# A change to a kernel

A Trainium2 kernel in Tile for eight cores. Each change is traced through the code before it is run; then its result is given, and at the end why.

## The inputs

From the reference program:

~~~python
kernel_name = 'mk_sandwich_d2_jaxref_r4_243eb2'
~~~

The reference program's inputs, by name, type and shape, before any split over the cores:

~~~text
L0_attn_hidden_states: bfloat16 [2, 1024, 512]
L0_attn_Wq: bfloat16 [512, 512]
L0_attn_Wk: bfloat16 [512, 512]
L0_attn_Wv: bfloat16 [512, 512]
L0_attn_Wo: bfloat16 [512, 512]
L0_ffn_w_gate: bfloat16 [2048, 512]
L0_ffn_w_up: bfloat16 [2048, 512]
L0_ffn_w_down: bfloat16 [512, 2048]
L1_attn_q_a_w: bfloat16 [384, 512]
L1_attn_q_a_ln_w: bfloat16 [384]
L1_attn_q_b_w: bfloat16 [3072, 384]
L1_attn_kv_a_w: bfloat16 [192, 512]
L1_attn_kv_a_ln_w: bfloat16 [128]
L1_attn_kv_b_w: bfloat16 [4096, 128]
L1_attn_o_w: bfloat16 [512, 2048]
L1_ffn_w_gate_up: bfloat16 [4096, 512]
L1_ffn_w_proj: bfloat16 [512, 2048]
~~~

## The kernel

This version passes the check below.

~~~python
import math
import ml_dtypes
import numpy as np
import concourse.bass as bass
from concourse import mybir
BF = mybir.dt.bfloat16
F32 = mybir.dt.float32
I32 = mybir.dt.int32
ALU = mybir.AluOpType
ACTF = mybir.ActivationFunctionType
AX = mybir.AxisListType
ALL8 = ("core_a", "core_b", "hbm")
GROUPS = [list(range(8))]
def input_shard_spec():
    return {
        "L0_ffn_w_gate": (ALL8, None),
        "L0_ffn_w_up": (ALL8, None),
        "L0_ffn_w_down": (None, ALL8),
        "L1_attn_q_b_w": (ALL8, None),
        "L1_attn_kv_b_w": (ALL8, None),
        "L1_attn_o_w": (None, ALL8),
        "L1_ffn_w_gate_up": (ALL8, None),
        "L1_ffn_w_proj": (None, ALL8),
    }
def _bf(a):
    return np.ascontiguousarray(a, dtype=np.float32).astype(ml_dtypes.bfloat16)
def _rope(dim):
    inv = 1.0 / 10000.0 ** (np.arange(0, dim, 2, dtype=np.float32) / dim)
    fr = np.outer(np.arange(1024, dtype=np.float32), inv)
    emb = np.concatenate([fr, fr], -1)
    return np.cos(emb), np.sin(emb)
def _rot_lhsT(dim):
    m = np.zeros((128, 128), np.float32)
    for p in range(128):
        d, base = p % dim, p - p % dim
        if d < dim // 2:
            m[base + d + dim // 2, p] = -1.0
        else:
            m[base + d - dim // 2, p] = 1.0
    return m
def _own_tokens(c):
    return np.array([128 * k + 16 * c + r for k in range(8) for r in range(16)])
def _tables():
    p = np.arange(128)
    c0, s0 = _rope(32)
    t0 = np.zeros((8, 128, 2, 128), np.float32)
    for c in range(8):
        tok = 128 * c + np.arange(128)
        t0[c, :, 0, :] = c0[tok][:, p % 32].T
        t0[c, :, 1, :] = s0[tok][:, p % 32].T
    c1, s1 = _rope(64)
    t1 = np.zeros((8, 128, 2 * 256 + 2 * 64 + 16), np.float32)
    for c in range(8):
        tok = _own_tokens(c)
        ct, st = c1[tok][:, p % 64].T, s1[tok][:, p % 64].T
        t1[c, :, 0:128], t1[c, :, 128:256] = ct, ct
        t1[c, :, 256:384], t1[c, :, 384:512] = st, st
        t1[c, :, 512:576] = c1[tok]
        sn = s1[tok].copy()
        sn[:, :32] *= -1.0
        t1[c, :, 576:640] = sn
        t1[c, :, 640:656] = -30000.0 * (p[:, None] > (16 * c + np.arange(16))[None, :])
    tri = -30000.0 * (p[:, None] > p[None, :])
    const = np.concatenate([np.eye(128), _rot_lhsT(32), _rot_lhsT(64), tri], axis=1)
    return _bf(t0), _bf(t1), _bf(const)
def kernel(tc, ins, outs):
    from contextlib import ExitStack
    nc = tc.nc
    with ExitStack() as es:
        E = mybir.EngineType
        es.enter_context(tc.manual_schedule(engines={E.PE, E.Activation, E.DVE, E.Pool, E.SP}))
        _body(tc, nc, ins, outs[0], es)
def _body(tc, nc, ins, out, es):
    from contextlib import ExitStack
    x_in = ins["L0_attn_hidden_states"]
    t0_np, t1_np, const_np = _tables()
    t0_d = nc.inline_tensor(t0_np, name="rope0")
    t1_d = nc.inline_tensor(t1_np, name="rope1")
    const_d = nc.inline_tensor(const_np, name="consts")
    V, A, P, T = nc.vector, nc.scalar, nc.gpsimd, nc.tensor
    top = es.enter_context(tc.sbuf_pool(name="top", bufs=1))
    st = es.enter_context(tc.sbuf_pool(name="st", bufs=2))
    pp = es.enter_context(tc.psum_pool(name="pp", bufs=2))
    def tl(shape, dt, name, pool=None):
        return (pool or top).tile(shape, dt, name=name)
    def psA(shape, dt=F32):
        return pp.tile(shape, dt, name="psA", tag="A")
    def psB(shape, dt=F32):
        return pp.tile(shape, dt, name="psB", tag="B")
    def psF(shape, dt=F32):
        return pp.tile(shape, dt, name="psF", tag="F")
    ffp = [tl([128, 8, 512], BF, "ff%d" % i) for i in range(6)]
    qabs = [tl([128, 8, 512], BF, "qabs%d" % h) for h in range(2)]
    qpe = tl([128, 8, 384], BF, "qpe")
    ckv_b = [tl([128, 8, 2, 128], BF, "ckv%d" % b) for b in range(2)]
    xres = [tl([128, 512], F32, "xres%d" % b) for b in range(2)]
    const = tl([128, 512], BF, "const")
    ident, rot32, rot64, tri = (const[:, i * 128:(i + 1) * 128] for i in range(4))
    t1 = tl([128, 656], BF, "t1")
    ones = tl([128, 128], BF, "ones")
    aT = tl([128, 4, 576], BF, "aT")
    q_send = [tl([128, 384], BF, "q_send%d" % h) for h in range(2)]
    qpe_send = tl([128, 384], BF, "qpe_send")
    wov_send = [tl([128, 512], BF, "wov_send%d" % h) for h in range(2)]
    ckv_send = [tl([128, 2, 128], BF, "ckv_send%d" % b) for b in range(2)]
    lnw = tl([128, 4], BF, "lnw")
    lnwf = tl([128, 4], F32, "lnwf")
    warm = tl([128, 512], BF, "warm")
    l0 = ExitStack()
    L0 = l0.enter_context(tc.sbuf_pool(name="L0", bufs=1))
    xbf = tl([128, 2, 512], BF, "xbf", L0)
    t0 = tl([128, 2, 128], BF, "t0", L0)
    q_all = tl([128, 8, 128], BF, "q_all", L0)
    k_all = tl([128, 8, 128], BF, "k_all", L0)
    v_all = tl([128, 8, 128], BF, "v_all", L0)
    vpad = [tl([128, 8, 128], BF, "vpad%d" % u, L0) for u in range(4)]
    at_send = tl([128, 8, 128], BF, "at_send", L0)
    at_all = tl([128, 8, 128], BF, "at_all", L0)
    f0_send = [tl([128, 512], BF, "f0_send%d" % i, L0) for i in range(6)]
    nat_f1 = tl([128, 3072], BF, "nat_f1")
    l0a = ExitStack()
    L0a = l0a.enter_context(tc.sbuf_pool(name="L0a", bufs=1))
    nat_w = {n: tl([128, 4, 512], BF, "nat_" + n, L0a) for n in "kqv"}
    wT = {n: tl([128, 4, 512], BF, "wT_" + n, L0a) for n in "kqv"}
    x0 = tl([128, 2, 512], BF, "x0", L0a)
    qk_send = {n: tl([128, 8, 128], BF, n + "_send", L0a) for n in "kq"}
    v_send = tl([128, 8, 128], BF, "v_send", L0a)
    nat_g = tl([128, 2, 512], BF, "nat_g", L0a)
    nat_u = tl([128, 2, 512], BF, "nat_u", L0a)
    nat_d = tl([128, 4, 256], BF, "nat_d", L0a)
    pid = nc.sync.partition_id()
    SP, AQ = nc.sync.dma_start, nc.scalar.dma_start
    wv = {n: ins["L0_attn_W" + n].rearrange("(a p) h -> p a h", p=128) for n in "kqvo"}
    xv = x_in.rearrange("b (c p) h -> c p b h", c=8)
    AQ(out=nat_w["k"][:], in_=wv["k"])
    AQ(out=const[:], in_=const_d[:, :])
    SP(out=x0[:], in_=xv[bass.ds(pid, 1)].rearrange("o p b h -> (o p) b h"))
    SP(out=nat_w["q"][:], in_=wv["q"])
    SP(out=t0[:], in_=t0_d[bass.ds(pid, 1)].rearrange("o p a t -> (o p) a t"))
    SP(out=nat_w["v"][:], in_=wv["v"])
    SP(out=nat_g[:], in_=ins["L0_ffn_w_gate"].rearrange("(a p) h -> p a h", p=128))
    SP(out=nat_u[:], in_=ins["L0_ffn_w_up"].rearrange("(a p) h -> p a h", p=128))
    SP(out=nat_d[:], in_=ins["L0_ffn_w_down"].rearrange("(a p) h -> p a h", p=128))
    V.memset(warm[:], 0.0)
    scr = st.tile([128, 8], F32, name="scr")
    A.activation(out=scr[:, 0:1], in_=warm[:, 0:1], func=ACTF.Exp)
    wps = psB([128, 512])
    for _ in range(14):
        T.matmul(wps[:], lhsT=warm[:, 0:128], rhs=warm[:], start=True, stop=True)
    mhalf = tl([128, 2], F32, "mhalf")
    P.memset(mhalf[:], -0.5)
    sel = tl([128, 2, 2], BF, "sel")
    P.memset(sel[:], 0.0)
    for b in range(2):
        for h in range(2):
            p_ = 64 - 64 * b + 32 * h
            P.memset(sel[p_:p_ + 1, b, h:h + 1], 1.0)
    P.memset(ones[:], 1.0)
    def rstd_of(var, eps, scale=1.0, n=1):
        r = st.tile([128, 2 * n], F32, name="rstd%d" % n, bufs=4)
        v, y = r[:, 0:n], r[:, n:2 * n]
        if isinstance(eps, float):
            P.tensor_scalar(out=v, in0=var, scalar1=scale, scalar2=eps, op0=ALU.mult, op1=ALU.add)
        else:
            P.tensor_tensor(out=v, in0=var, in1=eps, op=ALU.add)
        P.tensor_tensor(out=y, in0=v, in1=mhalf[:, 0:n], op=ALU.pow)
        return y
    def stats(src, mv):
        s = st.tile([128, 6], F32, name="bns", bufs=4)
        V.bn_stats(out=s[:], in_=src)
        V.bn_aggr(out=mv, in_=s[:])
    def ln_stats(src, eps=1e-5):
        mv = st.tile([128, 2], F32, name="mv", bufs=4)
        stats(src, mv[:])
        return mv[:, 0:1], rstd_of(mv[:, 1:2], eps)
    def ln_apply(dst, src, m, r):
        V.tensor_scalar(out=dst, in0=src, scalar1=m, scalar2=r, op0=ALU.subtract, op1=ALU.mult)
    def residual(b, psum, src, dst, fix=A):
        m, r = ln_stats(psum)
        yield
        V.scalar_tensor_tensor(out=dst, in0=psum, scalar=r, in1=src, op0=ALU.mult, op1=ALU.add)
        m2, r2 = ln_stats(dst)
        yield
        xn_b[b] = st.tile([128, 512], BF, name="xn")
        ln_apply(xn_b[b][:], dst, m2, r2)
        yield
        mr = st.tile([128, 1], F32, name="mr")
        if fix is A:
            V.tensor_scalar(out=mr[:], in0=m, scalar1=r, scalar2=-1.0, op0=ALU.mult, op1=ALU.mult)
            A.activation(out=dst, in_=dst, func=ACTF.Identity, bias=mr[:])
        else:
            P.tensor_tensor(out=mr[:], in0=m, in1=r, op=ALU.mult)
            P.tensor_scalar(out=dst, in0=dst, scalar1=mr[:], scalar2=None, op0=ALU.subtract)
    chains = []
    def tick(n=1):
        for _ in range(n):
            if chains:
                try:
                    next(chains[0])
                except StopIteration:
                    chains.pop(0)
    wo_y, xn_b, xT_b = {}, {}, {}
    def transp(xn, name, eng=None):
        xT = st.tile([128, 4, 128], BF, name=name)
        ps = psF([128, 4, 128], BF)
        for kt in range(4):
            T.transpose(out=ps[:, kt, :], in_=xn[:, kt * 128:(kt + 1) * 128], identity=ident)
        cp(eng or A, xT[:], ps[:])
        return xT
    def cp(eng, dst, src):
        if eng is A:
            A.copy(out=dst, in_=src)
        else:
            eng.tensor_copy(out=dst, in_=src)
    cc1_cm = tc.collective(
        replica_groups=GROUPS,
        shared_outs=[k_all[:], q_all[:], v_all[:], at_all[:]] + [t[:] for t in ffp] + [qabs[0][:, :, 0:384], qabs[1][:, :, 0:384], qpe[:]] + [t[:] for t in ckv_b],
        sems=16)
    cc1 = cc1_cm.__enter__()
    def bcast(cc, i, dst, src, a2a=False):
        if a2a:
            cc.remote_dma_broadcast_einops(dst, src, remote_sem=cc.sems[i], rearrange="R p S f -> S p R f")
        else:
            cc.remote_dma_broadcast_einops(dst, src, remote_sem=cc.sems[i], repeat="R p f -> S p R f")
        cc.wait_inc(cc.sems[i], 16, acquire=[dst])
    def w_transpose(n, engs):
        for hf in range(2):
            ps = psF([128, 4, 2, 128], BF)
            for a in range(2):
                for kt in range(4):
                    T.transpose(out=ps[:, kt, a, :], in_=nat_w[n][:, 2 * hf + a, kt * 128:(kt + 1) * 128], identity=ident)
            cp(engs[hf], wT[n][:, :, hf * 256:hf * 256 + 256].rearrange("p k (a f) -> p k a f", a=2), ps[:])
    w_transpose("k", (A, A))
    mv0 = st.tile([128, 2, 2], F32, name="mv0")
    for b in range(2):
        stats(x0[:, b, :], mv0[:, b, :])
    r0 = rstd_of(mv0[:, :, 1], 1e-5, 1.0, 2)
    xT0 = []
    xn0 = [st.tile([128, 512], BF, name="xn") for b in range(2)]
    for b in range(2):
        ln_apply(xn0[b][:], x0[:, b, :], mv0[:, b, 0:1], r0[:, b:b + 1])
    for _ in range(6):
        T.matmul(wps[:], lhsT=warm[:, 0:128], rhs=warm[:], start=True, stop=True)
    for b in range(2):
        xT0.append(transp(xn0[b], "xT", V))
    for u in range(4):
        P.memset(vpad[u][:], 0.0)
        c = (64 if u < 2 else 0) + 32 * (u % 2)
        P.memset(vpad[u][:, :, c:c + 32], 1.0)
    def qk_mm(n):
        ps = psA([128, 8, 128])
        for S in range(8):
            for kt in range(4):
                for b in range(2):
                    T.matmul(ps[64 * b:64 * b + 64, S, :], lhsT=wT[n][:, kt, S * 64:S * 64 + 64],
                             rhs=xT0[b][:, kt, :], start=kt == 0, stop=kt == 3)
        return ps
    def qk_ab(ps):
        ab = []
        for hf in range(2):
            raw = st.tile([128, 4, 128], BF, name="qk_raw", tag="qk_raw")
            cp(A, raw[:], ps[:, 4 * hf:4 * hf + 4, :])
            t = st.tile([128, 2, 4, 128], BF, name="qk_ab", tag="w2a", bufs=4)
            for i in range(2):
                V.tensor_tensor(out=t[:, i], in0=raw[:], in1=t0[:, i:i + 1, :].to_broadcast([128, 4, 128]), op=ALU.mult)
            ab.append(t)
        return ab
    def qk_rope(n, ab):
        for hf in range(2):
            ps2 = psB([128, 4, 128])
            for i, m in enumerate((ident, rot32)):
                T.matmul(ps2[:], lhsT=m, rhs=ab[hf][:, i], start=i == 0, stop=i == 1)
            cp(V if hf else A, qk_send[n][:, 4 * hf:4 * hf + 4, :], ps2[:])
    def v_proj(b):
        ps = psB([128, 512])
        for kt in range(4):
            T.matmul(ps[:], lhsT=xT0[b][:, kt, :], rhs=wT["v"][:, kt, :], start=kt == 0, stop=kt == 3)
        cp(A if b else V, v_send[:, :, b * 64:b * 64 + 64], ps[:].rearrange("p (s f) -> p s f", s=8))
    pk = qk_mm("k")
    w_transpose("q", (A, V))
    abk = qk_ab(pk)
    pq = qk_mm("q")
    w_transpose("v", (V, V))
    abq = qk_ab(pq)
    qk_rope("k", abk)
    bcast(cc1, 0, k_all[:], qk_send["k"][:], a2a=True)
    qk_rope("q", abq)
    bcast(cc1, 1, q_all[:], qk_send["q"][:], a2a=True)
    for b in range(2):
        v_proj(b)
    bcast(cc1, 2, v_all[:], v_send[:], a2a=True)
    for a in range(2):
        ps = psF([128, 2, 4, 128], BF)
        for i, w in enumerate((nat_g, nat_u)):
            for kt in range(4):
                T.transpose(out=ps[:, i, kt, :], in_=w[:, a, kt * 128:(kt + 1) * 128], identity=ident)
        for i in range(2):
            cp(A if i else V, f0_send[2 * a + i][:].rearrange("p (k f) -> p k f", k=4), ps[:, i])
    ps = psF([128, 2, 4, 128], BF)
    for i in range(2):
        for a in range(4):
            T.transpose(out=ps[:, i, a, :], in_=nat_d[:, a, i * 128:(i + 1) * 128], identity=ident)
    for i in range(2):
        cp(A if i else V, f0_send[4 + i][:].rearrange("p (k f) -> p k f", k=4), ps[:, i])
    for i in range(4):
        bcast(cc1, 3 + i, ffp[i][:], f0_send[i][:])
    l0a.close()
    L0b = l0.enter_context(tc.sbuf_pool(name="L0b", bufs=1, reuse_waits="tile"))
    kpad = [tl([128, 1024], BF, "kpad%d" % u, L0b) for u in range(4)]
    nat_w["o"] = tl([128, 4, 512], BF, "nat_o4", L0b)
    wo2 = tl([128, 4, 512], BF, "wo2", L0b)
    cat = [tl([128, 4, 128], BF, "cat%d" % b, L0b) for b in range(2)]
    nat_qb = tl([128, 2, 384], BF, "nat_qb", L0b)
    nat_qp = tl([128, 384], BF, "nat_qp", L0b)
    nat_kb = tl([128, 4, 128], BF, "nat_kb", L0b)
    nat_o = tl([128, 4, 256], BF, "nat_o", L0b)
    nat_qa = tl([128, 4, 512], BF, "nat_qa", L0b)
    nat_kva = tl([64, 512], BF, "nat_kva", L0b)
    for u in range(4):
        (V if u < 2 else P).memset(kpad[u][:], 0.0)
    SP(out=nat_w["o"][:], in_=wv["o"])
    SP(out=lnw[:, 0:3], in_=ins["L1_attn_q_a_ln_w"].rearrange("(a p) -> p a", p=128))
    SP(out=lnw[:, 3:4], in_=ins["L1_attn_kv_a_ln_w"].rearrange("(a p) -> p a", p=128))
    xs = x_in.rearrange("b (k c r) h -> c b k r h", k=8, c=8)
    for b in range(2):
        SP(out=xbf[:, b, :], in_=xs[bass.ds(pid, 1), b].rearrange("o k r h -> (o k) r h"))
    qb = ins["L1_attn_q_b_w"].rearrange("(h d) f -> d h f", h=2)
    SP(out=nat_qb[:], in_=qb[0:128])
    for h in range(2):
        SP(out=nat_qp[64 * h:64 * h + 64, :], in_=ins["L1_attn_q_b_w"][192 * h + 128:192 * h + 192, :])
    SP(out=nat_kb[:], in_=ins["L1_attn_kv_b_w"].rearrange("(a p) f -> p a f", p=128))
    SP(out=nat_qa[:, 0:3, :], in_=ins["L1_attn_q_a_w"].rearrange("(a p) f -> p a f", p=128))
    SP(out=nat_qa[:, 3, :], in_=ins["L1_attn_kv_a_w"][0:128, :])
    SP(out=nat_kva[:], in_=ins["L1_attn_kv_a_w"][128:192, :])
    SP(out=nat_o[:], in_=ins["L1_attn_o_w"].rearrange("(a p) f -> p a f", p=128))
    SP(out=t1[:], in_=t1_d[bass.ds(pid, 1)].rearrange("o p f -> (o p) f"))
    SP(out=nat_f1[:, 0:2048].rearrange("p (a h) -> p a h", a=4), in_=ins["L1_ffn_w_gate_up"].rearrange("(a p) h -> p a h", p=128))
    SP(out=nat_f1[:, 2048:3072].rearrange("p (a h) -> p a h", a=4), in_=ins["L1_ffn_w_proj"].rearrange("(a p) h -> p a h", p=128))
    defer = []
    def late(eng, dst, src):
        if eng is A:
            defer.append(lambda: cp(eng, dst, src))
        else:
            cp(eng, dst, src)
    def flush():
        while defer:
            defer.pop(0)()
    def side_wo(q):
        ps = psF([128, 2, 4, 128], BF)
        for i in range(2):
            for a in range(4):
                T.transpose(out=ps[:, i, a, :], in_=nat_w["o"][:, a, 256 * q + 128 * i:256 * q + 128 * i + 128], identity=ident)
        late(V, wo2[:, 2 * q:2 * q + 2, :].rearrange("p r (a f) -> p r a f", a=4), ps[:])
    def side_qa(a):
        ps = psF([128, 4, 128], BF)
        for kt in range(4):
            T.transpose(out=ps[:, kt, :], in_=nat_qa[:, a, kt * 128:(kt + 1) * 128], identity=ident)
        late(V, aT[:, :, a * 128:(a + 1) * 128], ps[:])
    def side_kva():
        ps = psF([128, 4, 64], BF)
        for kt in range(4):
            T.transpose(out=ps[:, kt, :], in_=nat_kva[:, kt * 128:(kt + 1) * 128], identity=ident[0:64, 0:64])
        late(V, aT[:, :, 512:576], ps[:])
    def side_qp():
        ps = psF([128, 3, 128], BF)
        for kt in range(3):
            T.transpose(out=ps[:, kt, :], in_=nat_qp[:, kt * 128:(kt + 1) * 128], identity=ident)
        V.tensor_tensor(out=qpe_send[:].rearrange("p (k f) -> p k f", k=3), in0=ps[:],
                        in1=lnwf[:, 0:3].unsqueeze(2).to_broadcast([128, 3, 128]), op=ALU.mult)
    def side_qabs(h):
        ps = psF([128, 3, 128])
        for kt in range(3):
            T.matmul(ps[:, kt, :], lhsT=nat_qb[:, h, kt * 128:(kt + 1) * 128], rhs=nat_kb[:, 2 * h, :], start=True, stop=True)
        V.tensor_tensor(out=q_send[h][:].rearrange("p (k f) -> p k f", k=3), in0=ps[:],
                     in1=lnwf[:, 0:3].unsqueeze(2).to_broadcast([128, 3, 128]), op=ALU.mult)
    oT = {}
    def side_oT(h):
        ps = psF([128, 4, 128], BF)
        for a in range(4):
            T.transpose(out=ps[:, a, :], in_=nat_o[:, a, h * 128:(h + 1) * 128], identity=ident)
        oT[h] = st.tile([128, 4, 128], BF, name="oT")
        late(V, oT[h][:], ps[:])
    def side_wov(h):
        ps = psF([128, 512])
        T.matmul(ps[:], lhsT=nat_kb[:, 2 * h + 1, :], rhs=oT[h][:], start=True, stop=True)
        V.tensor_scalar(out=wov_send[h][:], in0=ps[:], scalar1=lnwf[:, 3:4], scalar2=None, op0=ALU.mult)
    qsum = tl([128, 48], F32, "qsum")
    qscl = tl([128, 3, 48], BF, "qscl")
    def quant_sum(i):
        V.tensor_reduce(out=qsum[:, 8 * i:8 * i + 8], in_=nat_f1[:, 512 * i:512 * i + 512].rearrange("p (g e) -> p g e", e=64),
                        axis=AX.X, op=ALU.add, apply_absolute_value=True)
    def quant_scale():
        V.tensor_scalar(out=qscl[:, 0], in0=qsum[:], scalar1=1.0 / 64.0, scalar2=1e-8, op0=ALU.mult, op1=ALU.max)
        for k, f in ((1, 0.5), (2, -0.5)):
            V.tensor_scalar(out=qscl[:, k], in0=qscl[:, 0], scalar1=f, scalar2=None, op0=ALU.mult)
    def quant(i):
        g3 = nat_f1[:, 512 * i:512 * i + 512].rearrange("p (g e) -> p g e", e=64)
        qa = st.tile([128, 2, 8, 64], BF, name="qq", tag="w2a", bufs=4)
        bc = lambda k: qscl[:, k, 8 * i:8 * i + 8].unsqueeze(2).to_broadcast([128, 8, 64])
        V.tensor_tensor(out=qa[:, 0], in0=g3, in1=bc(1), op=ALU.is_gt)
        V.tensor_tensor(out=qa[:, 1], in0=g3, in1=bc(2), op=ALU.is_lt)
        P.tensor_tensor(out=qa[:, 0], in0=qa[:, 0], in1=qa[:, 1], op=ALU.subtract)
        P.tensor_tensor(out=g3, in0=qa[:, 0], in1=bc(0), op=ALU.mult)
    def f1_tr(i):
        ps = psF([128, 4, 128], BF)
        for kt in range(4):
            if i < 4:
                src = nat_f1[:, i * 512 + kt * 128:i * 512 + kt * 128 + 128]
            else:
                src = nat_f1[:, 2048 + kt * 256 + (i - 4) * 128:2048 + kt * 256 + (i - 4) * 128 + 128]
            T.transpose(out=ps[:, kt, :], in_=src, identity=ident)
        cp(V, f1_send[i][:].rearrange("p (k f) -> p k f", k=4), ps[:])
    side = []
    def fill(n=1):
        for _ in range(n):
            if side:
                side.pop(0)()
    sc0 = 1.0 / math.sqrt(32.0)
    def kv_pad(u):
        V.tensor_copy(out=kpad[u][32 * u:32 * u + 32, :].rearrange("p (r f) -> p r f", r=8), in_=k_all[32 * u:32 * u + 32, :, :])
        c = (0 if u < 2 else 64) + 32 * (u % 2)
        V.tensor_copy(out=vpad[u][:, :, c:c + 32], in_=v_all[:, :, 32 * u:32 * u + 32])
    for u in range(2):
        kv_pad(u)
    wps = psB([128, 512])
    for _ in range(9):
        T.matmul(wps[:], lhsT=warm[:, 0:128], rhs=warm[:], start=True, stop=True)
    chunks = {(0, 512, 1024): ((0,), (1,), (2,), (3,), (4,), (5, 7), (6,)), (0, 0, 512): ((0,), (1, 3), (2,)),
              (1, 512, 1024): ((0,), (1,), (2,), (3,), (4,), (5, 7), (6,)), (1, 256, 512): ((0, 1), (2, 3)), (1, 0, 256): ((0, 1),)}
    steps = []
    for (b, lo, hi), groups in chunks.items():
        for g in groups:
            pieces, off = [], 0
            for j in g:
                q0 = max(lo, 128 * j)
                pieces.append((j, q0, off, hi - q0))
                off += hi - q0
            steps.append((b, lo, hi, pieces, off, g is groups[0], g is groups[-1]))
    s_t, p_t, o_t = {}, {}, {}
    def qk0(i):
        b, lo, hi, pieces, _, _, _ = steps[i]
        s_t[i] = psA([128, 2, 512])
        for h in range(2):
            for j, q0, off, w in pieces:
                T.matmul(s_t[i][:, h, off:off + w], lhsT=kpad[2 * b + h][:, j * 128:(j + 1) * 128],
                         rhs=q_all[:, q0 // 128:hi // 128, :], start=True, stop=128 * j < lo)
                if 128 * j >= lo:
                    T.matmul(s_t[i][:, h, off:off + 128], lhsT=ident, rhs=tri, start=False, stop=True)
    def exp0(i):
        n = steps[i][4]
        p_t[i] = st.tile([128, 2, 512], BF, name="pT", tag="pT", bufs=3)
        A.activation(out=p_t[i][:, :, 0:n], in_=s_t[i][:, :, 0:n], func=ACTF.Exp, scale=sc0)
    def pv0(i):
        b, lo, hi, pieces, _, first, last = steps[i]
        if first:
            o_t[b, lo] = psB([128, 512])
        for k, (j, q0, off, w) in enumerate(pieces):
            for h in range(2):
                T.matmul(o_t[b, lo][:, q0 - lo:hi - lo], lhsT=vpad[2 * b + h][:, j, :], rhs=p_t[i][:, h, off:off + w],
                         start=(first and k == 0 and h == 0), stop=(last and k == len(pieces) - 1 and h == 1))
    o_sb, lrep = {}, {}
    def norm_a(b, lo, hi):
        o_sb[b, lo] = st.tile([128, 512], BF, name="o_sb", tag="w2a", bufs=4)
        late(A, o_sb[b, lo][:, 0:hi - lo], o_t[b, lo][:, 0:hi - lo])
    def norm_b(b, lo, hi):
        n = (hi - lo) // 128
        ps = psF([128, 8])
        for k in range(n):
            T.matmul(ps[:, 2 * k:2 * k + 2], lhsT=o_sb[b, lo][:, 128 * k:128 * k + 128], rhs=sel[:, b, :], start=True, stop=True)
        r = st.tile([128, 8], F32, name="l_r")
        V.reciprocal(out=r[:, 0:2 * n], in_=ps[:, 0:2 * n])
        lrep[b, lo] = st.tile([128, 4, 2, 2, 32], BF, name="lrep", tag="qk_raw")
        for d in range(2):
            V.tensor_copy(out=lrep[b, lo][:, 0:n, d], in_=r[:, 0:2 * n].rearrange("p (k h) -> p k h", h=2).unsqueeze(3).to_broadcast([128, n, 2, 32]))
    def norm_c(b, lo, hi):
        n = (hi - lo) // 128
        n0 = 64 * b
        ps = psF([128, 4, 128])
        for k in range(n):
            T.matmul(ps[:, k, :], lhsT=lrep[b, lo][:, k].rearrange("p d h f -> p (d h f)"), rhs=ident, start=True, stop=True)
        g = lo // 128
        V.tensor_tensor(out=at_send[n0:n0 + 64, :, 16 * g:16 * (g + n)].rearrange("p c (k r) -> p k c r", k=n),
                        in0=o_sb[b, lo][n0:n0 + 64, 0:hi - lo].rearrange("p (k c r) -> p k c r", k=n, c=8),
                        in1=ps[n0:n0 + 64, 0:n].rearrange("p k (c r) -> p k c r", c=8), op=ALU.mult)
    def wo_mm(b):
        av = at_all[64 * b:64 * b + 64].rearrange("p (m s) f -> p s m f", s=2)
        for d in range(2):
            V.tensor_copy(out=cat[b][64 * d:64 * d + 64], in_=av[:, d])
        wo_y[b] = psF([128, 512])
        for m in range(4):
            T.matmul(wo_y[b][:], lhsT=cat[b][:, m, :], rhs=wo2[:, m, :], start=m == 0, stop=m == 3)
        chains.append(residual(b, wo_y[b][:], xbf[:, b, :], xres[b][:], A if b else P))
    def send_at(b):
        bcast(cc1, 9 + b, at_all[64 * b:64 * b + 64], at_send[64 * b:64 * b + 64], a2a=True)
    side += [lambda q=q: side_wo(q) for q in range(2)] + [side_qp]
    side += [lambda h=h: side_qabs(h) for h in range(2)]
    side += [side_kva] + [lambda a=a: side_qa(a) for a in (3, 0, 1, 2)]
    side += [lambda h=h: side_oT(h) for h in range(2)] + [lambda h=h: side_wov(h) for h in range(2)]
    assert len(side) <= 15
    qk0(0)
    qk0(1)
    todo = {2: lambda: kv_pad(2), 3: lambda: kv_pad(3), 15: lambda: wo_mm(0)}
    V.tensor_copy(out=lnwf[:], in_=lnw[:])
    nrm = []
    for i, (b, lo, hi, pieces, _, first, last) in enumerate(steps):
        exp0(i)
        flush()
        if i + 2 < len(steps):
            qk0(i + 2)
        if nrm:
            nrm.pop(0)()
        elif i in todo:
            todo[i]()
        elif i > 3 and len(side) > 4:
            fill()
        pv0(i)
        if i >= 15:
            tick()
        if i == 12:
            send_at(0)
            for k in range(4, 6):
                bcast(cc1, 3 + k, ffp[k][:], f0_send[k][:])
        if last:
            norm_a(b, lo, hi)
            nrm += [lambda: None, lambda b=b, lo=lo, hi=hi: norm_b(b, lo, hi), lambda b=b, lo=lo, hi=hi: norm_c(b, lo, hi)]
            if lo == 0:
                nrm.pop(-3)
    flush()
    tick(9)
    while len(nrm) > 1:
        nrm.pop(0)()
    xT_b[0] = transp(xn_b[0], "xT", A)
    rest = side[:]
    side.clear()
    hT = {}
    def gu_steps(b, gw, uw):
        def step(g):
            ps = psA([128, 2, 4, 128])
            for i, w in enumerate((gw, uw)):
                for e in range(4):
                    for kt in range(4):
                        T.matmul(ps[:, i, e, :], lhsT=w(g, e, kt), rhs=xT_b[b][:, kt, :], start=kt == 0, stop=kt == 3)
            sg = st.tile([128, 4, 128], BF, name="sg", tag="sg", bufs=2)
            A.activation(out=sg[:], in_=ps[:, 0], func=ACTF.Silu)
            hT[b, g] = st.tile([128, 4, 128], BF, name="hT%d" % g)
            V.tensor_tensor(out=hT[b, g][:], in0=sg[:], in1=ps[:, 1], op=ALU.mult)
        return step
    def gu(b, gw, uw, post=None):
        f = gu_steps(b, gw, uw)
        for g in range(4):
            f(g)
            if post:
                post(b, g)
            tick()
            fill()
    def down(b, dw):
        y = psB([128, 512])
        for g in range(4):
            for e in range(4):
                T.matmul(y[:], lhsT=hT[b, g][:, e, :], rhs=dw(g, e), start=g + e == 0, stop=g + e == 6)
        return y
    f0g = lambda g, e, kt: ffp[2 * (g // 2)][:, 4 * (g % 2) + e, kt * 128:kt * 128 + 128]
    f0u = lambda g, e, kt: ffp[2 * (g // 2) + 1][:, 4 * (g % 2) + e, kt * 128:kt * 128 + 128]
    f0d = lambda g, e: ffp[4 + g // 2][:, 4 * (g % 2) + e, :]
    qaT, ql, qr, kn_b, qn_b = {}, {}, {}, {}, {}
    f = gu_steps(0, f0g, f0u)
    for g in range(4):
        f(g)
        if g == 0:
            nrm.pop(0)()
            send_at(1)
    while len(rest) > 2:
        rest.pop(0)()
    flush()
    wo_mm(1)
    tick()
    tick()
    tick()
    y0 = down(0, f0d)
    tick(9)
    while rest:
        rest.pop(0)()
    flush()
    for h in range(2):
        bcast(cc1, 11 + h, qabs[h][:, :, 0:384], q_send[h][:])
    bcast(cc1, 13, qpe[:], qpe_send[:])
    chains.append(residual(0, y0[:], xres[0][:], xres[0][:]))
    xT_b[1] = transp(xn_b[1], "xT", A)
    tick()
    l0.close()
    L1 = es.enter_context(tc.sbuf_pool(name="L1", bufs=1, reuse_waits="tile"))
    wov = [tl([128, 8, 512], BF, "wov%d" % h, L1) for h in range(2)]
    for b in range(2):
        qaT[b] = tl([128, 3, 128], BF, "qaT%d" % b, L1)
        ql[b] = tl([128, 16, 128], BF, "ql%d" % b, L1)
        qr[b] = tl([128, 8, 128], BF, "qr%d" % b, L1)
    kc = [tl([128, 1024], BF, "kc%d" % b, L1) for b in range(2)]
    kp = [[tl([128, 1024], BF, "kp%d%d" % (b, g), L1) for g in range(2)] for b in range(2)]
    f1_send = [tl([128, 512], BF, "f1_send%d" % i, L1) for i in range(6)]
    ckn = [tl([128, 8, 128], BF, "ckn%d" % b, L1) for b in range(2)]
    latn = [tl([128, 16, 128], BF, "latn%d" % b, L1) for b in range(2)]
    yout = [tl([128, 512], BF, "yout%d" % b, L1) for b in range(2)]
    y_all = qabs
    side += [lambda i=i: quant_sum(i) for i in range(6)]
    P_ms = [lambda b=b, g=g: P.memset(kp[b][g][64 - 64 * g:128 - 64 * g, :], 0.0) for b in range(2) for g in range(2)]
    gu(1, f0g, f0u, lambda b, g: P_ms[g]())
    tick(9)
    def kv_pre(b, pool=None):
        pk = (pool or psA)([128, 192])
        for kt in range(4):
            T.matmul(pk[:], lhsT=xT_b[b][:, kt, :], rhs=aT[:, kt, 384:576], start=kt == 0, stop=kt == 3)
        return pk
    def q_pre(b, pool=None):
        pq = (pool or psA)([128, 384])
        for kt in range(4):
            T.matmul(pq[:], lhsT=xT_b[b][:, kt, :], rhs=aT[:, kt, 0:384], start=kt == 0, stop=kt == 3)
        return pq
    def kv_norm(b, pk):
        sq = st.tile([128, 384], F32, name="sq", tag="w2a", bufs=4)
        ss = st.tile([128, 1], F32, name="ss")
        A.activation(out=sq[:, 0:128], in_=pk[:, 0:128], func=ACTF.Square, accum_out=ss[:])
        kp = st.tile([128, 2, 64], F32, name="kpr")
        V.tensor_tensor(out=kp[:, 0], in0=pk[:, 128:192], in1=t1[:, 512:576], op=ALU.mult)
        V.tensor_tensor(out=kp[:, 1, 0:32], in0=pk[:, 160:192], in1=t1[:, 576:608], op=ALU.mult)
        V.tensor_tensor(out=kp[:, 1, 32:64], in0=pk[:, 128:160], in1=t1[:, 608:640], op=ALU.mult)
        kn = st.tile([128, 256], BF, name="kn")
        V.tensor_tensor(out=kn[:, 128:256].rearrange("p (d f) -> p d f", d=2), in0=kp[:, 0:1].to_broadcast([128, 2, 64]),
                        in1=kp[:, 1:2].to_broadcast([128, 2, 64]), op=ALU.add)
        r1 = rstd_of(ss[:], 1e-6, 1.0 / 128.0)
        V.tensor_scalar(out=kn[:, 0:128], in0=pk[:, 0:128], scalar1=r1, scalar2=None, op0=ALU.mult)
        kn_b[b] = kn
    def q_norm(b, pq):
        sq = st.tile([128, 384], F32, name="sq", tag="w2a", bufs=4)
        ss = st.tile([128, 1], F32, name="ss")
        A.activation(out=sq[:], in_=pq[:], func=ACTF.Square, accum_out=ss[:])
        r2 = rstd_of(ss[:], 1e-6, 1.0 / 384.0)
        qn = st.tile([128, 384], BF, name="qn")
        V.tensor_scalar(out=qn[:], in0=pq[:], scalar1=r2, scalar2=None, op0=ALU.mult)
        qn_b[b] = qn
    def kv_send(b):
        ps = psF([128, 2, 128], BF)
        for i in range(2):
            T.transpose(out=ps[:, i, :], in_=kn_b[b][:, i * 128:(i + 1) * 128], identity=ident)
        A.copy(out=ckv_send[b][:], in_=ps[:])
        bcast(cc1, 14 + b, ckv_b[b][:].rearrange("p r a f -> p r (a f)"), ckv_send[b][:].rearrange("p a f -> p (a f)"))
    def q_T(b):
        ps = psF([128, 3, 128], BF)
        for i in range(3):
            T.transpose(out=ps[:, i, :], in_=qn_b[b][:, i * 128:(i + 1) * 128], identity=ident)
        A.copy(out=qaT[b][:], in_=ps[:])
    def q_lat(b, g):
        ps = psA([128, 8, 128])
        for e in range(8):
            h = 8 * g + e
            for kt in range(3):
                T.matmul(ps[:, e, :], lhsT=qabs[h % 2][:, h // 2, kt * 128:kt * 128 + 128], rhs=qaT[b][:, kt, :], start=kt == 0, stop=kt == 2)
        A.activation(out=ql[b][:, 8 * g:8 * g + 4, :], in_=ps[:, 0:4], func=ACTF.Copy, scale=lnwf[:, 3:4])
        V.tensor_scalar(out=ql[b][:, 8 * g + 4:8 * g + 8, :], in0=ps[:, 4:8], scalar1=lnwf[:, 3:4], scalar2=None, op0=ALU.mult)
    qab = {}
    def q_pe(b, g, pool=None):
        ps = (pool or psB)([128, 4, 128])
        for e in range(4):
            for kt in range(3):
                T.matmul(ps[:, e, :], lhsT=qpe[:, 4 * g + e, kt * 128:kt * 128 + 128], rhs=qaT[b][:, kt, :], start=kt == 0, stop=kt == 2)
        qab[b, g] = ab = st.tile([128, 2, 4, 128], BF, name="qp_ab")
        def out():
            for d in range(2):
                V.tensor_tensor(out=ab[:, d], in0=ps[:], in1=t1[:, 256 * d:256 * d + 128].unsqueeze(1).to_broadcast([128, 4, 128]), op=ALU.mult)
        out()
    def q_rope(b, g, pool=None):
        ps2 = (pool or psA)([128, 4, 128])
        for d, m in enumerate((ident, rot64)):
            T.matmul(ps2[:], lhsT=m, rhs=qab[b, g][:, d], start=d == 0, stop=d == 1)
        if pool:
            late(V, qr[b][:, 4 * g:4 * g + 4, :], ps2[:])
        else:
            A.copy(out=qr[b][:, 4 * g:4 * g + 4, :], in_=ps2[:])
    def k_sort(b):
        src = ckv_b[b][:].rearrange("p r a (k t) -> p a k r t", k=8)
        kk = lambda t: t.rearrange("p (k r t) -> p k r t", k=8, r=8)
        V.tensor_copy(out=kk(kc[b][:]), in_=src[:, 0])
        V.tensor_copy(out=kk(kp[b][0][0:64]), in_=src[0:64, 1])
        cp(A if b == 0 else P, kk(kp[b][1][64:128]), src[64:128, 1])
    def k_nat(b):
        ps = psF([128, 8, 128], BF)
        for j in range(8):
            T.transpose(out=ps[:, j, :], in_=kc[b][:, 128 * j:128 * j + 128], identity=ident)
        V.tensor_copy(out=ckn[b][:], in_=ps[:])
    xT_b[0] = transp(xn_b[0], "xT", A)
    pk = kv_pre(0)
    kv_norm(0, pk)
    pq = q_pre(0)
    q_norm(0, pq)
    A.activation(out=scr[:, 1:2], in_=warm[:, 0:1], func=ACTF.Exp)
    y1 = down(1, f0d)
    fill(10)
    kv_send(0)
    q_T(0)
    chains.append(residual(1, y1[:], xres[1][:], xres[1][:]))
    tick()
    for g in range(2):
        q_pe(0, g)
        tick()
        q_lat(0, g)
        tick()
    tick(9)
    xT_b[1] = transp(xn_b[1], "xT", A)
    pk = kv_pre(1, psB)
    kv_norm(1, pk)
    pq = q_pre(1, psB)
    q_norm(1, pq)
    for g in range(2):
        q_rope(0, g)
    kv_send(1)
    cc1_cm.__exit__(None, None, None)
    cc2_cm = tc.collective(replica_groups=GROUPS, shared_outs=[t[:] for t in wov] + [t[:] for t in ffp], sems=8)
    cc2 = cc2_cm.__enter__()
    for h in range(2):
        bcast(cc2, h, wov[h][:], wov_send[h][:])
    sc1 = 192.0 ** -0.5
    packs = tuple((j,) for j in range(8))
    steps1 = [(b, hf, n) for b in range(2) for hf in range(2) for n in range(8)]
    s1, p1, lat, acc, rl = {}, {}, {}, {}, {}
    def pieces1(n):
        off, res = 0, []
        for j in packs[n]:
            res.append((j, 16 * j, off, 128 - 16 * j))
            off += 128 - 16 * j
        return res
    def qk1(i):
        b, hf, n = steps1[i]
        s1[i] = psA([128, 2, 4, 128])
        for j, q0, off, w in pieces1(n):
            kt_ = lambda a: (kc[b], kp[b][0], kp[b][1])[a][:, 128 * j:128 * j + 128]
            for g in range(2):
                qlv = ql[b][:, 8 * hf:8 * hf + 8, q0:128].rearrange("p (m s) f -> p s m f", s=2)[:, g]
                T.matmul(s1[i][:, g, :, off:off + w], lhsT=kt_(0), rhs=qlv, start=True, stop=False)
                T.matmul(s1[i][:, g, :, off:off + 16], lhsT=ident, rhs=t1[:, 640:656].unsqueeze(1).to_broadcast([128, 4, 16]), start=False, stop=False)
                T.matmul(s1[i][:, g, :, off:off + w], lhsT=kt_(1 + g), rhs=qr[b][:, 4 * hf:4 * hf + 4, q0:128], start=False, stop=True)
    def exp1(i):
        b, hf, n = steps1[i]
        _, _, off, w = pieces1(n)[-1]
        if n == 0:
            acc[b, hf] = st.tile([128, 8, 128], BF, name="acc", tag="w2a", bufs=4)
            p = acc[b, hf]
        else:
            p = st.tile([128, 8, 128], BF, name="pT1", tag="pT", bufs=3)
        p1[i] = p
        A.activation(out=p[:, :, 0:off + w], in_=s1[i][:, :, :, 0:off + w].rearrange("p g m f -> p (g m) f"), func=ACTF.Exp, scale=sc1)
    def pv1(i):
        b, hf, n = steps1[i]
        if n == 0:
            lat[b, hf] = [psB([128, 4, 128]) for _ in range(2)]
        for j, q0, off, w in pieces1(n):
            for g in range(2):
                T.matmul(lat[b, hf][g][:, :, q0:128], lhsT=ckn[b][:, j, :], rhs=p1[i][:, 4 * g:4 * g + 4, off:off + w], start=j == 0, stop=j == 7)
        if n:
            a = acc[b, hf]
            for j, q0, off, w in pieces1(n):
                V.tensor_tensor(out=a[:, :, q0:128], in0=a[:, :, q0:128], in1=p1[i][:, :, off:off + w], op=ALU.add)
    lsb = {}
    def lat_out(b, hf):
        t = st.tile([128, 2, 4, 128], BF, name="latsb", tag="w2a", bufs=4)
        late(A, t[:, 0], lat[b, hf][0][:])
        V.tensor_copy(out=t[:, 1], in_=lat[b, hf][1][:])
        lsb[b, hf] = t
    def l_sum(b, hf):
        ps = psF([128, 8])
        for i in range(8):
            T.matmul(ps[:, i:i + 1], lhsT=acc[b, hf][:, i, :], rhs=ones[:, 0:1], start=True, stop=True)
        r = st.tile([128, 8], F32, name="rl")
        V.reciprocal(out=r[:], in_=ps[:])
        rb = st.tile([128, 8], BF, name="rlb")
        V.tensor_copy(out=rb[:], in_=r[:])
        rl[b, hf] = rb
    def l_bc(b, hf, g):
        ps = psF([128, 4, 128])
        for m in range(4):
            i = 4 * g + m
            T.matmul(ps[:, m, :], lhsT=rl[b, hf][:, i:i + 1].to_broadcast([128, 128]), rhs=ident, start=True, stop=True)
        V.tensor_tensor(out=latn[b][:, 8 * hf:8 * hf + 8, :].rearrange("p (m s) f -> p s m f", s=2)[:, g],
                        in0=lsb[b, hf][:, g], in1=ps[:], op=ALU.mult)
    y_o = {}
    def o_proj(b):
        y_o[b] = psF([128, 512])
        for h in range(16):
            T.matmul(y_o[b][:], lhsT=latn[b][:, h, :], rhs=wov[h % 2][:, h // 2, :], start=h == 0, stop=h == 15)
    side.clear()
    def q_lat1(g):
        ps = psF([128, 4, 128])
        for e in range(4):
            h = 4 * g + e
            for kt in range(3):
                T.matmul(ps[:, e, :], lhsT=qabs[h % 2][:, h // 2, kt * 128:kt * 128 + 128], rhs=qaT[1][:, kt, :], start=kt == 0, stop=kt == 2)
        V.tensor_scalar(out=ql[1][:, 4 * g:4 * g + 4, :], in0=ps[:], scalar1=lnwf[:, 3:4], scalar2=None, op0=ALU.mult)
    side += [lambda: q_T(1)]
    for g in range(2):
        side += [lambda g=g: q_pe(1, g, psF), lambda g=g: q_lat1(2 * g), lambda g=g: q_lat1(2 * g + 1), lambda g=g: q_rope(1, g, psF)]
    k_sort(0)
    k_nat(0)
    quant_scale()
    qk1(0)
    qk1(1)
    qsteps, tsteps = [1, 5, 9, 12, 17, 20], [7, 11, 15, 19, 23, 25]
    for i, (b, hf, n) in enumerate(steps1):
        exp1(i)
        flush()
        if i + 2 < len(steps1):
            qk1(i + 2)
        if i > 0 and i % 2 == 0:
            fill()
        pv1(i)
        if i in qsteps:
            quant(qsteps.index(i))
        if i in tsteps:
            t = tsteps.index(i)
            f1_tr(t)
            bcast(cc2, 2 + t, ffp[t][:], f1_send[t][:])
        if i == 26:
            cc2_cm.__exit__(None, None, None)
            cc3_cm = tc.collective(replica_groups=GROUPS, shared_outs=[t[:] for t in y_all], sems=2)
            cc3 = cc3_cm.__enter__()
        if i == 4:
            k_sort(1)
        if i == 6:
            k_nat(1)
        if n == 7:
            lat_out(b, hf)
        pb, ph = ((b, 0) if hf else (b - 1, 1))
        if pb >= 0:
            if n == 0:
                l_sum(pb, ph)
            if n in (1, 2):
                l_bc(pb, ph, n - 1)
        if (b, hf, n) == (1, 0, 4):
            o_proj(0)
            chains.append(residual(0, y_o[0][:], xres[0][:], xres[0][:], P))
        if n < 6:
            tick()
        if (b, hf, n) == (1, 1, 5):
            xT_b[0] = transp(xn_b[0], "xT")
    flush()
    f1g = lambda g, e, kt: ffp[g][:, e, kt * 128:kt * 128 + 128]
    f1u = lambda g, e, kt: ffp[g][:, 4 + e, kt * 128:kt * 128 + 128]
    f1d = lambda g, e: ffp[4 + g % 2][:, (4 * e + g) // 2, :]
    side.clear()
    side += [lambda: l_sum(1, 1), lambda: l_bc(1, 1, 0), lambda: l_bc(1, 1, 1)]
    s2t = {}
    def square(b, g):
        s2t[b, g] = st.tile([128, 4, 128], BF, name="s2", tag="w2a", bufs=4)
        P.tensor_tensor(out=s2t[b, g][:], in0=hT[b, g][:], in1=hT[b, g][:], op=ALU.mult)
    def ssq_mm(b):
        ps = psF([128, 1])
        for g in range(4):
            for e in range(4):
                T.matmul(ps[:], lhsT=s2t[b, g][:, e, :], rhs=ones[:, 0:1], start=g + e == 0, stop=g + e == 6)
        ev = st.tile([128, 1], F32, name="ev")
        V.tensor_scalar(out=ev[:], in0=ps[:], scalar1=1e-5 / 2048.0, scalar2=1e-5 * float(np.finfo(np.float32).eps), op0=ALU.mult, op1=ALU.add)
        return ev
    flush()
    gu(0, f1g, f1u, square)
    o_proj(1)
    chains.append(residual(1, y_o[1][:], xres[1][:], xres[1][:]))
    tick()
    def final(b, y, ev):
        m, r = ln_stats(y[:], ev[:])
        yield
        mr = st.tile([128, 1], F32, name="mr")
        t = st.tile([128, 512], F32, name="yt", tag="pT", bufs=3)
        V.tensor_tensor(out=mr[:], in0=m, in1=r, op=ALU.mult)
        V.scalar_tensor_tensor(out=t[:], in0=y[:], scalar=r, in1=xres[b][:], op0=ALU.mult, op1=ALU.add)
        V.tensor_scalar(out=yout[b][:], in0=t[:], scalar1=mr[:], scalar2=None, op0=ALU.subtract)
        bcast(cc3, b, y_all[b][:], yout[b][:])
    def store(b):
        ov = out[b].rearrange("(k c r) h -> c k r h", k=8, c=8)
        for R in range(8):
            (nc.sync if R % 2 else nc.scalar).dma_start(out=ov[R], in_=y_all[b][:, R, :])
    yd0 = down(0, f1d)
    tick(9)
    xT_b[1] = transp(xn_b[1], "xT", V)
    ev0 = ssq_mm(0)
    chains.append(final(0, yd0, ev0))
    gu(1, f1g, f1u, square)
    yd1 = down(1, f1d)
    ev1 = ssq_mm(1)
    chains.append(final(1, yd1, ev1))
    tick(9)
    cc3_cm.__exit__(None, None, None)
    store(0)
    store(1)
~~~

## The check

Each version is built for the chip and then run in the instruction-level simulator with its race detector on. The run must end, and the outputs must be finite and agree with the reference within bounds. A version can fail by a data race, a semaphore race, a deadlock, NaN or inf, wrong values, a read of memory that it has not written, or a refusal by the build. The simulator fills memory that was never written with NaN and refuses most reads of bytes that still belong to an earlier tile. Tile gives a tile its slot at its first write; tiles of one tag take their slots in the order in which the code first writes them, while other ready work may be reordered; a deadlock over slots is found when the kernel is built.

## Change 1, to the kernel above

~~~diff
--- before.py
+++ after.py
@@ -9,6 +9,7 @@
 ALU = mybir.AluOpType
 ACTF = mybir.ActivationFunctionType
 AX = mybir.AxisListType
+E = mybir.EngineType
 ALL8 = ("core_a", "core_b", "hbm")
 GROUPS = [list(range(8))]
 def input_shard_spec():
@@ -59,15 +60,14 @@
         sn = s1[tok].copy()
         sn[:, :32] *= -1.0
         t1[c, :, 576:640] = sn
-        t1[c, :, 640:656] = -30000.0 * (p[:, None] > (16 * c + np.arange(16))[None, :])
-    tri = -30000.0 * (p[:, None] > p[None, :])
+        t1[c, :, 640:656] = -1e30 * (p[:, None] > (16 * c + np.arange(16))[None, :])
+    tri = -1e30 * (p[:, None] > p[None, :])
     const = np.concatenate([np.eye(128), _rot_lhsT(32), _rot_lhsT(64), tri], axis=1)
     return _bf(t0), _bf(t1), _bf(const)
 def kernel(tc, ins, outs):
     from contextlib import ExitStack
     nc = tc.nc
     with ExitStack() as es:
-        E = mybir.EngineType
         es.enter_context(tc.manual_schedule(engines={E.PE, E.Activation, E.DVE, E.Pool, E.SP}))
         _body(tc, nc, ins, outs[0], es)
 def _body(tc, nc, ins, out, es):
@@ -191,6 +191,54 @@
         else:
             P.tensor_tensor(out=mr[:], in0=m, in1=r, op=ALU.mult)
             P.tensor_scalar(out=dst, in0=dst, scalar1=mr[:], scalar2=None, op0=ALU.subtract)
+    okt, okn, bad = {}, {}, {}
+    def check_rows(key, r, n):
+        if key not in okt:
+            okt[key] = tl([128, 16], BF, "ok%s" % key)
+            okn[key] = 0
+        c = st.tile([128, 8], F32, name="okc")
+        V.tensor_scalar(out=c[:, 0:n], in0=r, scalar1=1e-30, scalar2=1e20, op0=ALU.max, op1=ALU.min)
+        V.tensor_tensor(out=okt[key][:, okn[key]:okn[key] + n], in0=c[:, 0:n], in1=r, op=ALU.is_equal)
+        okn[key] += n
+    def flag_mm(key):
+        assert okn[key] == 16
+        ps = psF([128, 16])
+        T.matmul(ps[0:1, :], lhsT=ones[:, 0:1], rhs=okt[key][:], start=True, stop=True)
+        return ps
+    def flag_set(key, ps):
+        m = st.tile([1, 1], F32, name="okm")
+        bad[key] = tl([1, 1], I32, "bad%s" % key)
+        V.tensor_reduce(out=m[:], in_=ps[0:1, :], axis=AX.X, op=ALU.min)
+        V.tensor_scalar(out=bad[key][:], in0=m[:], scalar1=127.5, scalar2=None, op0=ALU.is_lt)
+    def guarded(key, redo):
+        f = nc.values_load(bad[key][0:1, 0:1], engines=[E.PE, E.Activation, E.DVE], min_val=0, max_val=1)
+        with tc.If(f > 0):
+            redo()
+    def safe_rows(nk, mm, scale):
+        halves = []
+        mx = st.tile([128, 4], F32, name="smx")
+        ls = st.tile([128, 4], F32, name="sls")
+        p = st.tile([128, 1024], BF, name="sp", tag="pT", bufs=3)
+        n2 = (nk + 511) // 512
+        for hf in range(n2):
+            ps = psF([128, 512])
+            w = min(512, nk - 512 * hf)
+            mm(hf, ps, w)
+            halves.append((ps, w))
+            V.tensor_reduce(out=mx[:, hf:hf + 1], in_=ps[:, 0:w], axis=AX.X, op=ALU.max)
+        V.tensor_reduce(out=mx[:, 2:3], in_=mx[:, 0:n2], axis=AX.X, op=ALU.max)
+        V.tensor_scalar(out=mx[:, 3:4], in0=mx[:, 2:3], scalar1=-scale, scalar2=None, op0=ALU.mult)
+        for hf, (ps, w) in enumerate(halves):
+            A.activation(out=p[:, 512 * hf:512 * hf + w], in_=ps[:, 0:w], func=ACTF.Exp, scale=scale, bias=mx[:, 3:4], accum_out=ls[:, hf:hf + 1])
+        V.tensor_reduce(out=ls[:, 2:3], in_=ls[:, 0:n2], axis=AX.X, op=ALU.add)
+        V.reciprocal(out=ls[:, 3:4], in_=ls[:, 2:3])
+        V.tensor_scalar(out=p[:, 0:nk], in0=p[:, 0:nk], scalar1=ls[:, 3:4], scalar2=None, op0=ALU.mult)
+        ps = psF([128, 8, 128], BF)
+        for j in range(nk // 128):
+            T.transpose(out=ps[:, j, :], in_=p[:, 128 * j:128 * j + 128], identity=ident)
+        pT = st.tile([128, 8, 128], BF, name="spT", tag="pT", bufs=3)
+        V.tensor_copy(out=pT[:, 0:nk // 128, :], in_=ps[:, 0:nk // 128, :])
+        return pT
     chains = []
     def tick(n=1):
         for _ in range(n):
@@ -472,9 +520,28 @@
         lrep[b, lo] = st.tile([128, 4, 2, 2, 32], BF, name="lrep", tag="qk_raw")
         for d in range(2):
             V.tensor_copy(out=lrep[b, lo][:, 0:n, d], in_=r[:, 0:2 * n].rearrange("p (k h) -> p k h", h=2).unsqueeze(3).to_broadcast([128, n, 2, 32]))
+        check_rows("a%d" % b, r[:, 0:2 * n], 2 * n)
+    def redo0(b):
+        for qt in range(8):
+            for h in range(2):
+                u = 2 * b + h
+                def mm(hf, ps, w):
+                    d = 128 * qt - 512 * hf
+                    if d > 0:
+                        T.matmul(ps[:, 0:min(d, w)], lhsT=q_all[:, qt, :], rhs=kpad[u][:, 512 * hf:512 * hf + min(d, w)], start=True, stop=True)
+                    if d < 512:
+                        T.matmul(ps[:, d:d + 128], lhsT=q_all[:, qt, :], rhs=kpad[u][:, 128 * qt:128 * qt + 128], start=True, stop=False)
+                        T.matmul(ps[:, d:d + 128], lhsT=tri, rhs=ident, start=False, stop=True)
+                pT = safe_rows(128 * qt + 128, mm, sc0)
+                ps = psF([128, 128])
+                for j in range(qt + 1):
+                    T.matmul(ps[:], lhsT=vpad[u][:, j, :], rhs=pT[:, j, :], start=j == 0, stop=j == qt)
+                r0_ = 64 * b + 32 * h
+                V.tensor_copy(out=at_send[r0_:r0_ + 32, :, 16 * qt:16 * qt + 16], in_=ps[r0_:r0_ + 32, :].rearrange("p (c r) -> p c r", c=8))
     def norm_c(b, lo, hi):
         n = (hi - lo) // 128
         n0 = 64 * b
+        fl = flag_mm("a%d" % b) if b == 0 and lo == 0 else None
         ps = psF([128, 4, 128])
         for k in range(n):
             T.matmul(ps[:, k, :], lhsT=lrep[b, lo][:, k].rearrange("p d h f -> p (d h f)"), rhs=ident, start=True, stop=True)
@@ -482,6 +549,8 @@
         V.tensor_tensor(out=at_send[n0:n0 + 64, :, 16 * g:16 * (g + n)].rearrange("p c (k r) -> p k c r", k=n),
                         in0=o_sb[b, lo][n0:n0 + 64, 0:hi - lo].rearrange("p (k c r) -> p k c r", k=n, c=8),
                         in1=ps[n0:n0 + 64, 0:n].rearrange("p k (c r) -> p k c r", c=8), op=ALU.mult)
+        if fl is not None:
+            flag_set("a%d" % b, fl)
     def wo_mm(b):
         av = at_all[64 * b:64 * b + 64].rearrange("p (m s) f -> p s m f", s=2)
         for d in range(2):
@@ -517,6 +586,7 @@
         if i >= 15:
             tick()
         if i == 12:
+            guarded("a0", lambda: redo0(0))
             send_at(0)
             for k in range(4, 6):
                 bcast(cc1, 3 + k, ffp[k][:], f0_send[k][:])
@@ -530,6 +600,8 @@
     while len(nrm) > 1:
         nrm.pop(0)()
     xT_b[0] = transp(xn_b[0], "xT", A)
+    fl = flag_mm("a1")
+    flag_set("a1", fl)
     rest = side[:]
     side.clear()
     hT = {}
@@ -568,6 +640,7 @@
         f(g)
         if g == 0:
             nrm.pop(0)()
+            guarded("a1", lambda: redo0(1))
             send_at(1)
     while len(rest) > 2:
         rest.pop(0)()
@@ -773,6 +846,9 @@
         rb = st.tile([128, 8], BF, name="rlb")
         V.tensor_copy(out=rb[:], in_=r[:])
         rl[b, hf] = rb
+        check_rows("b%d" % b, r[:], 8)
+    def flag1(b):
+        flag_set("b%d" % b, flag_mm("b%d" % b))
     def l_bc(b, hf, g):
         ps = psF([128, 4, 128])
         for m in range(4):
@@ -785,6 +861,24 @@
         y_o[b] = psF([128, 512])
         for h in range(16):
             T.matmul(y_o[b][:], lhsT=latn[b][:, h, :], rhs=wov[h % 2][:, h // 2, :], start=h == 0, stop=h == 15)
+    def redo1(b):
+        mk = st.tile([128, 8, 128], BF, name="smk", tag="pT", bufs=3)
+        V.memset(mk[:], 0.0)
+        for j in range(8):
+            if j:
+                V.memset(mk[:, j, 0:16 * j], -1e30)
+            V.tensor_copy(out=mk[:, j, 16 * j:16 * j + 16], in_=t1[:, 640:656])
+        for h in range(16):
+            def mm(hf, ps, w):
+                T.matmul(ps[:], lhsT=ql[b][:, h, :], rhs=kc[b][:, 512 * hf:512 * hf + 512], start=True, stop=False)
+                T.matmul(ps[:], lhsT=qr[b][:, h // 2, :], rhs=kp[b][h % 2][:, 512 * hf:512 * hf + 512], start=False, stop=False)
+                for j in range(4):
+                    T.matmul(ps[:, 128 * j:128 * j + 128], lhsT=mk[:, 4 * hf + j, :], rhs=ident, start=False, stop=j == 3)
+            pT = safe_rows(1024, mm, sc1)
+            ps = psF([128, 128])
+            for j in range(8):
+                T.matmul(ps[:], lhsT=ckn[b][:, j, :], rhs=pT[:, j, :], start=j == 0, stop=j == 7)
+            V.tensor_copy(out=latn[b][:, h, :], in_=ps[:])
     side.clear()
     def q_lat1(g):
         ps = psF([128, 4, 128])
@@ -832,7 +926,10 @@
                 l_sum(pb, ph)
             if n in (1, 2):
                 l_bc(pb, ph, n - 1)
-        if (b, hf, n) == (1, 0, 4):
+        if (b, hf, n) == (1, 0, 3):
+            flag1(0)
+        if (b, hf, n) == (1, 0, 5):
+            guarded("b0", lambda: redo1(0))
             o_proj(0)
             chains.append(residual(0, y_o[0][:], xres[0][:], xres[0][:], P))
         if n < 6:
@@ -844,7 +941,7 @@
     f1u = lambda g, e, kt: ffp[g][:, 4 + e, kt * 128:kt * 128 + 128]
     f1d = lambda g, e: ffp[4 + g % 2][:, (4 * e + g) // 2, :]
     side.clear()
-    side += [lambda: l_sum(1, 1), lambda: l_bc(1, 1, 0), lambda: l_bc(1, 1, 1)]
+    side += [lambda: l_sum(1, 1), lambda: l_bc(1, 1, 0), lambda: (l_bc(1, 1, 1), flag1(1))]
     s2t = {}
     def square(b, g):
         s2t[b, g] = st.tile([128, 4, 128], BF, name="s2", tag="w2a", bufs=4)
@@ -859,6 +956,7 @@
         return ev
     flush()
     gu(0, f1g, f1u, square)
+    guarded("b1", lambda: redo1(1))
     o_proj(1)
     chains.append(residual(1, y_o[1][:], xres[1][:], xres[1][:]))
     tick()
~~~

### Trace

1. The diff, in order.
 - `E` moves to module level.
 - Both masks become `-1e30` (`tri`, and `t1` columns 640:656).
 - New helpers: `check_rows` (tiles `ok*`, `okc`), `flag_mm` (PSUM tag F), `flag_set` (`okm`, `bad*`), `guarded` (`values_load` and `tc.If`), `safe_rows` (two or more F banks, tag `pT`, `smx`, `sls`).
 - `norm_b` gains `check_rows`; `redo0` rewrites `at_send`; `norm_c` gains the flag for a0.
 - Step 12 and `g == 0` gain a guard before `send_at`; the a1 flag follows `transp`.
 - `l_sum` gains `check_rows`; `flag1` and `redo1` (rewrites `latn`) are new.
 - `o_proj(0)` moves from n=4 to n=5 behind a guard; `flag1(1)` joins the third side entry; a b1 guard precedes `o_proj(1)`.

2. Does `-1e30` make NaN in the always-run path? In `qk0`, `lhsT=ident, rhs=tri` sums one product 1·(-1e30) and zeros times finite values. bf16 holds 1e30 as a finite number. The score becomes about -1e30, scaled by 0.177 to about -1.8e29, and the Trainium skill gives exp of a far negative input as about 0. `-1e30 * False` is -0.0, which adds nothing. Diagonal entries stay, so with ordinary scores each sum is positive. Closed.

3. Do the asserts `okn[key] == 16` hold?
 - a0: groups (0,512,1024) and (0,0,512) each have n=4, so 8 + 8 = 16.
 - Steps 0..6 are the first group and 7..9 the second. `norm_a` comes at i=9, `norm_b` at i=10, `norm_c` with the flag at i=11, and the guard at i=12.
 - a1: n=4, 2, 2 gives 8 + 4 + 4 = 16. At i=18 `nrm` gets [None, b256, c256]. At i=19 None is popped, then [None, b0, c0] is appended and `pop(-3)` removes that None, leaving four. The `while len(nrm) > 1` loop runs b256, c256, b0; `flag_mm("a1")` follows, and c0 runs at g=0 before the guard.
 - b0: `l_sum(0,0)` at i=8 and `l_sum(0,1)` at i=16, 8 each; `flag1(0)` at i=19, guard at i=21.
 - b1: `l_sum(1,0)` at i=24, `l_sum(1,1)` as the first side entry; `flag1(1)` is in the third entry. `gu(0, f1g, ...)` fills once per g, so all three are drained by g=2, and `bad["b1"]` exists when the guard reads it.

4. What does the flag compute? `c = min(max(r,1e-30),1e20)` in fp32, then `is_equal` with r gives 1.0 in bf16. All 16 columns are written on 128 partitions. The matmul with `ones[:, 0:1]` writes row 0 of 16 columns, each 128. `flag_set` reads only `ps[0:1, :]`, so no unwritten PSUM is read. min = 128 is not below 127.5, so `bad` = 0. One PSUM tensor input per Vector instruction; the int32 output is in SBUF. With ordinary sums the branch is not taken.

5. Are PSUM slots enough? Tags A (2 banks ×2), B (1×2) and F (1×2) fill eight banks, and no tag is added. In `norm_c` with b=0 and lo=0, `fl` takes one F slot and `ps` the other; both matmul sets are issued, then V reads both. Nothing between them needs a third. In `safe_rows`, up to two score banks are held; the transpose tile needs the first to be released, which the Exp activations do once `mx` is ready and `p` and `ls` have their slots. It advances. On entry at i=12, g=0, i=21 and after `gu(0)`, earlier F tiles all have readers already issued: `wo_y[0]` was read by its chain before `tick(9)` ended, and no deferred A copy remains from side work, since those use `late(V, ...)`.

6. Does tag `pT` (3 slots) deadlock in `redo1`? `mk` stays live over 16 heads, with `sp` and `spT` alternating. If slots rotated strictly, head 1's `sp` would want the slot of `mk`. The printed code decides: in tag `w2a` (4 slots) acc00 at i=0, qq at 1, qq at 5, latsb at 7, then acc01 at i=8 would hit acc00's slot before `l_sum(0,0)`, which PE issues after `pv1(8)`, itself waiting for acc01. That kernel builds, so a freed slot is taken from a pool. Head 1's `sp` takes whichever of the two non-mask slots is free. At i=21 the earlier `pT1` tiles have all been read by `pv1`, and p1[22] is not yet written. All three are 2048 bytes, the size of the tag. Closed.

7. Is the fallback itself well formed, since it is built whether taken or not? For qt=0, hf=0: d=0, only the diagonal is written, w=128. For qt=5: hf=0 has d=640 and writes 512 columns; hf=1 has d=128, w=256, writes 0:128 and then diagonal 128:256. For qt=7, hf=1: d=384, w=512. The second `start=True` clears the bank's bits after the first group is complete and leaves data alone, as the Trainium skill's PSUM page states; the mask then adds on bits just set. `r0_=64*b+32*h` matches the `vpad` value columns. In `redo1` the mask blocks queries below 16j, as key tile j requires. Only PE, Activation and DVE act, matching the `engines` list; no Pool or DMA is inside. Operands are bf16, accumulators fp32.

8. Who writes before each new read, and what orders the sends? `at_send` is written by `norm_c`, perhaps rewritten in the branch, then broadcast; `latn` likewise before `o_proj`. All are tile accesses, so dependencies are tracked. `kpad`, `vpad`, `q_all` live until `l0.close()`, after both redo0 guards. `ql`, `qr`, `kc`, `kp`, `ckn` are in L1, which stays open to the kernel's end.

9. Does moving `o_proj(0)` starve the chain? `residual(0)` ticks at i=21, 24, 25, 26; `xn_b[0]` is set at i=25, and `transp` is at i=29. `y_o[0]` holds one F slot from 21 to 24; `f1_tr` at 23 and `l_sum` at 24 use the other in turn. Fits.

10. Space: new tiles are at most 32 bytes of data per slot; small growth, no sum needed. `ok*` and `bad*` go into `top` while L0 is open, as `qsum` does; the b ones come after L1 opens, which the lines alone do not prove harmless but nothing contradicts.

11. Weighing. No certain fault appears. The riskiest new access is the conditional rewrite of `at_send` while cc1 is open, closed by the guard standing before `send_at` on tracked tiles. The remaining doubt is how the builder treats a three-engine branch under the manual schedule. The forecast is a pass.

Verdict before the run: it passes the check (chance of passing: 70 in 100).

### Result

The version passed the check.

## Why change 1 passed

A near version deadlocked:

~~~text
concourse.bass_interp.DeadlockException: Deadlock detected!
Tile smk_4389 (needed by I-4388, BassTileConditionalBlock from kernel.py::215) is waiting for a slot of tag 'w2a' of pool 'st' (bufs=4); all of that tag's slots are held by s2_4223, s2_4278, s2_4323, s2_4374.
If the tiles on a line above must be live at the same time, raise bufs= for their tag or give some of them another tag.
Core 0, ins I-5159, InstMatmult from kernel.py::863 deadlocked waiting for instruction I-4452, InstTensorCopy from kernel.py::881 to complete in instruction I-5159
[cut]
~~~

From that version to this one:

~~~diff
--- before.py
+++ after.py
@@ -863,5 +863,5 @@
             T.matmul(y_o[b][:], lhsT=latn[b][:, h, :], rhs=wov[h % 2][:, h // 2, :], start=h == 0, stop=h == 15)
     def redo1(b):
-        mk = st.tile([128, 8, 128], BF, name="smk", tag="w2a", bufs=4)
+        mk = st.tile([128, 8, 128], BF, name="smk", tag="pT", bufs=3)
         V.memset(mk[:], 0.0)
         for j in range(8):
~~~

The version could most easily have broken at the slot that `redo1` takes for its mask. The printed line is `mk = st.tile([128, 8, 128], BF, name="smk", tag="pT", bufs=3)`.

The near version put `smk` in `w2a`, and its message names the holders of all four slots: `s2_4223`, `s2_4278`, `s2_4323`, `s2_4374`. Those are the tiles of `square(0, g)`, g = 0 to 3, written during `gu(0, f1g, f1u, square)`. Their last reader is the matmul in `ssq_mm(0)`, which the code issues only after `guarded("b1", lambda: redo1(1))`, `o_proj(1)` and `down(0, f1d)`. The conditional block therefore needs a slot that is freed only by instructions behind it. The build found the cycle, so there was no program.

In `pT` nothing is live at that guard: the `pT1` tiles of steps 25 to 31 were read by `pv1` inside the loop, and `yt` comes later, in `final`. The mask takes one slot, and `sp` and `spT` of each head use the other two. At b0, i=21, `pv1(21)` has been issued and `exp1(22)` has not.

The rule, that a tile waits until its tag has a free slot, comes from the message.

On a chip. No chip run of this version is shown, and a pass in the simulator leaves that open.

The trace in hindsight. Step 6 decided it: it asked about the right tag and found at most the mask plus two tiles live. It argued the b0 guard, i=21, and did not examine the b1 guard after `gu(0, f1g, f1u, square)`, where the near version failed; its per-head argument carries over.

False step: 10, "at most 32 bytes of data per slot". `okt` is [128, 16] bf16, 32 bytes, and `okc` is [128, 8] F32, also 32, but step 6 itself gives the new `pT` tiles as 2048 bytes, in existing slots; the growth stays small.

Step 3 also miscounts `nrm` for a1. At i=18 the entry popped is `norm_b` of (1, 512, 1024), so its `norm_c` still stands first and is what i=19 pops, not None. Five entries remain, not four, and the `while` loop runs None, b256, c256 and b0. The sum of 16 and the place of c0 are unchanged.

The pass settles the doubts on the three-engine branch and on opening `ok*` and `bad*` late. The branches being taken is not run as far as printed.

To carry over. When a helper allocates from a shared tag, list at each call site the tag's tiles whose last reader is issued after the call; if they fill `bufs` and each of those readers has to stand behind the new tile's first write, as `ssq_mm(0)` stood behind the conditional block here, the new tile can never get a slot.
